# A change to a kernel

A Trainium2 kernel in raw Bass. Each change is traced through the code before it is run; then its result is given, and at the end why.

## The inputs

From the reference program:

~~~python
kernel_name = 'mk_adaln_d2_jaxref_r8_8f4403'
~~~

The reference program's inputs, by name, type and shape:

~~~text
L0_attn_x: float32 [2, 1024, 128]
L0_attn_w_qkv: float32 [384, 128]
L0_attn_w_proj: float32 [128, 128]
L0_attn_b_proj: float32 [128]
L0_attn_lambda_q1: float32 [4]
L0_attn_lambda_k1: float32 [4]
L0_attn_lambda_q2: float32 [4]
L0_attn_lambda_k2: float32 [4]
L0_attn_sub_norm_w: float32 [8]
L0_ffn_Wqkv: float32 [6, 128, 3072]
L0_ffn_q_scale: float32 [6, 64]
L0_ffn_k_scale: float32 [6, 64]
L0_ffn_Wo: float32 [6, 1024, 128]
L0_ffn_ln_g: float32 [6, 128]
L0_ffn_ln_b: float32 [6, 128]
L0_ffn_W1: float32 [6, 128, 682]
L0_ffn_b1: float32 [6, 682]
L0_ffn_W2: float32 [6, 341, 128]
L0_ffn_b2: float32 [6, 128]
L0_c: float32 [2, 128]
L0_wmod: float32 [128, 768]
L1_attn_Wq: float32 [128, 1024]
L1_attn_Wk: float32 [128, 1024]
L1_attn_Wv: float32 [128, 1024]
L1_attn_Wo: float32 [1024, 128]
L1_attn_bo: float32 [128]
L1_ffn_router_indices: int32 [256, 2]
L1_ffn_routing_weights: float32 [256, 8]
L1_ffn_gate_up_proj: float32 [8, 128, 256]
L1_ffn_gate_up_proj_bias: float32 [8, 256]
L1_ffn_down_proj: float32 [8, 128, 128]
L1_ffn_down_proj_bias: float32 [8, 128]
L1_c: float32 [2, 128]
L1_wmod: float32 [128, 768]
~~~

## The kernel

This version passes the check below. Parts that the changes do not touch are left out, as marked.

~~~python
from contextlib import ExitStack
import numpy as np
import concourse.bass as bass
from concourse import mybir
ALU = mybir.AluOpType
ACT = mybir.ActivationFunctionType
AX = mybir.AxisListType
F32 = mybir.dt.float32
BF16 = mybir.dt.bfloat16
I32 = mybir.dt.int32
ds = bass.ds
P = 128
# ... lines 13 to 18 left out
HEADS_B, DH, W = 16, 64, 32
INNER = HEADS_B * DH
# ... lines 21 to 48 left out
def rotary_constants():
    half = np.arange(0, DH, 2, dtype=np.float32)
    inv_freq = (1.0 / np.float32(10000.0) ** (half / np.float32(DH))).astype(np.float32)
# ... lines 52 to 54 left out
    base = ((half + np.float32(0.4 * DH)) / np.float32(1.4 * DH)).astype(np.float32)
# ... lines 56 to 59 left out
    sin[:, :DH // 2] *= -1
    inv = np.float32(1.0) / scale
    table = np.stack([cos * scale, sin * scale, cos * inv, sin * inv]).astype(np.float32)
    return np.ascontiguousarray(table.reshape(4, TILES_PER_BATCH, P, DH).transpose(2, 0, 1, 3))
# ... lines 64 to 66 left out
    before = np.where(k >= a, 0.0, -1e30)
# ... lines 68 to 74 left out
def layer_norm(nc, tag, res, src, dst, scale, shift, groups, width, eps, update=None, staggered=False):
    mean_mat, ident = res["mean_mat"], res["ident"]
    chunks = width // P
    with nc.cleanup_on_exit(), ExitStack() as ctx:
        def sb(name, shape, dt=F32):
            return ctx.enter_context(nc.sbuf_tensor(tag + name, shape, dt))
        def sem(name):
            return nc.alloc_semaphore(tag + name)
        centred = [sb(f"centred{i}", [P, width]) for i in range(2)]
        square = [sb(f"square{i}", [P, width]) for i in range(2)]
        sd = [sb(f"sd{i}", [P, chunks]) for i in range(2)]
        inv_sd = [sb(f"inv_sd{i}", [P, chunks]) for i in range(2)]
        normed = [sb(f"normed{i}", [P, width]) for i in range(2)]
# ... lines 88 to 102 left out
        def _(pe):
            for n, (at, batch) in enumerate(groups):
# ... lines 105 to 107 left out
                pe.matmul(ps_mean[n % 2][:, 0:width], mean_mat[:], src[:, at:at + width], start=True, stop=True).then_inc(mean_ready, 1)
# ... lines 109 to 131 left out
        def _(dve):
            for n, (at, batch) in enumerate(groups):
                if update is None:
                    dve.sem_inc(updated, 1)
                else:
                    other, gain = update
                    dve.scalar_tensor_tensor(out=src[:, at:at + width], in0=other[:, at:at + width], scalar=gain[:, batch:batch + 1],
                                             in1=src[:, at:at + width], op0=ALU.mult, op1=ALU.add).then_inc(updated, 1)
            def centre(n):
# ... lines 141 to 144 left out
                dve.tensor_tensor(centred[n % 2][:], src[:, at:at + width], ps_mean[n % 2][:, 0:width], ALU.subtract).then_inc(centred_ready, 1)
            centre(0)
            for n, (at, batch) in enumerate(groups):
# ... lines 148 to 154 left out
                dve.tensor_tensor(normed[n % 2][:], centred[n % 2][:], ps_spread[n % 2][:, 0:width], ALU.mult).then_inc(normed_ready, 1)
                dve.wait_ge(normed_ready, n + 1)
                if staggered:
                    dve.tensor_scalar(dst[0:64, at:at + width], normed[n % 2][0:64], scale[0:64, batch:batch + 1], shift[0:64, batch:batch + 1],
                                      ALU.mult, ALU.add)
                    dve.tensor_scalar(dst[64:P, at + 1:at + 1 + width], normed[n % 2][64:P], scale[64:P, batch:batch + 1], shift[64:P, batch:batch + 1],
                                      ALU.mult, ALU.add).then_inc(done, 1)
                else:
                    dve.tensor_scalar(dst[:, at:at + width], normed[n % 2][:], scale[:, batch:batch + 1], shift[:, batch:batch + 1],
                                      ALU.mult, ALU.add).then_inc(done, 1)
STATE_GROUPS = [(group_column(n), n // 2) for n in range(GROUPS)]
def load_and_modulate(nc, res, x_in, consts_in, c_in, wmod_in):
    x, ident, mod = res["x"], res["ident"], res["mod"]
    with nc.cleanup_on_exit(), ExitStack() as ctx:
        def sb(name, shape, dt=F32):
            return ctx.enter_context(nc.sbuf_tensor("p_" + name, shape, dt))
        def sem(name):
            return nc.alloc_semaphore("p_" + name)
# ... lines 173 to 238 left out
        def _(dve):
# ... lines 240 to 255 left out
            dve.tensor_scalar(mod[:, :, 1::3, :], raw[:, :, 1::3, :], 1.0, None, ALU.add).then_inc(steps, 1)
# ... lines 257 to 260 left out
            dve.scalar_tensor_tensor(out=mod[:, :, 2::3, :], in0=sign[:], scalar=-1.0, in1=size[:], op0=ALU.add, op1=ALU.mult).then_inc(steps, 1)
def project_maps(nc, res, h, ins):
    ident = res["ident"]
    terms_q, terms_k, v_aug = res["terms_q"], res["terms_k"], res["v_aug"]
    with nc.cleanup_on_exit(), ExitStack() as ctx:
        def sb(name, shape, dt=F32):
            return ctx.enter_context(nc.sbuf_tensor("q_" + name, shape, dt))
        def sem(name):
            return nc.alloc_semaphore("q_" + name)
# ... lines 270 to 298 left out
        def _(sp):
            sp.dma_start(w_rows[:, 0:3, :], ins["L0_attn_w_qkv"].rearrange("(a p) n -> p a n", p=P)).then_inc(loaded, 16)
            sp.dma_start(w_rows[:, 3, :], ins["L0_attn_w_proj"]).then_inc(loaded, 16)
            for i, name in enumerate(("q1", "k1", "q2", "k2")):
# ... lines 303 to 306 left out
            for i, (to, names) in enumerate(((terms_q, TERMS_Q), (terms_k, TERMS_K))):
# ... lines 308 to 311 left out
                for t, name in enumerate(names):
# ... lines 313 to 355 left out
        def _(dve):
# ... lines 357 to 370 left out
            dve.tensor_reduce(lam_sums[:], lam_products[:], AX.X, ALU.add).then_inc(lam_steps, 1)
# ... lines 372 to 374 left out
            dve.tensor_scalar(res["minus_lam"][:], res["minus_lam"][:], -LAMBDA_INIT, None, ALU.add).then_inc(lam_steps, 1)
# ... lines 376 to 378 left out
def join_maps(nc, res):
    x, joined, head_mean, ident = res["x"], res["joined"], res["head_mean"], res["ident"]
    with nc.cleanup_on_exit(), ExitStack() as ctx:
        def sb(name, shape, dt=F32):
            return ctx.enter_context(nc.sbuf_tensor("j_" + name, shape, dt))
        def sem(name):
            return nc.alloc_semaphore("j_" + name)
# ... lines 386 to 426 left out
        def _(dve):
# ... lines 428 to 432 left out
            def join(n):
# ... lines 434 to 439 left out
                dve.scalar_tensor_tensor(out=diff[n % 2][:], in0=mean[n % 2][:, 1], scalar=res["minus_lam"][:, 0:1], in1=mean[n % 2][:, 0],
                                         op0=ALU.mult, op1=ALU.add).then_inc(diff_ready, 1)
# ... lines 442 to 454 left out
            def update(n):
                at = group_column(n)
                dve.wait_ge(gated_ready, n + 1)
                dve.tensor_tensor(x[:, at:at + GROUP], x[:, at:at + GROUP], gated[n % 2][:], ALU.add).then_inc(x_ready, 1)
# ... lines 459 to 537 left out
def attention_maps(nc, res):
    terms_q, terms_k, v_aug, joined, ident = res["terms_q"], res["terms_k"], res["v_aug"], res["joined"], res["ident"]
    ident_b = res["ident_b"]
    with nc.cleanup_on_exit(), ExitStack() as ctx:
# ... lines 542 to 545 left out
        def sem(name):
            return nc.alloc_semaphore("a_" + name)
# ... lines 548 to 680 left out
        def _(pe):
# ... lines 682 to 706 left out
            def weigh(w):
# ... lines 708 to 714 left out
                for place, (side, half) in enumerate(((1, 0), (1, 1), (0, 0), (0, 1))):
# ... lines 716 to 749 left out
        def _(dve):
            for u in range(UNITS * PAIRS_A):
# ... lines 752 to 755 left out
                dve.tensor_reduce(minus_max[p % 2][:, side, 0, qt:qt + 1], ps_max[u % 2][:], AX.X, ALU.max, negate=True).then_inc(max_taken, 1)
def exp_of(n):
    return 2 * (n // 3) + (n % 3 == 2)
def local_blocks(nc, res, wts):
    y, z, ident, ident_b, mean_mat = res["y"], res["z"], res["ident"], res["ident_b"], res["mean_mat"]
    rope_base, band, inner_tile = res["rope_base"], res["band"], res["inner_tile"]
    PAIRS = HEADS_B // 2
    with nc.cleanup_on_exit(), ExitStack() as ctx:
        def sb(name, shape, dt=F32):
            return ctx.enter_context(nc.sbuf_tensor("b_" + name, shape, dt))
        def pb(name, shape, dt=F32):
            return ctx.enter_context(nc.psum_tensor("b_" + name, shape, dt))
        def sem(name):
            return nc.alloc_semaphore("b_" + name)
        w_qkv = sb("w_qkv", [P, 2 * 3 * INNER])
        w_o = sb("w_o", [P, PAIRS, D])
        w_1 = sb("w_1", [P, 2 * MLP])
        w_2 = sb("w_2", [P, 3, D])
        bias_1 = sb("bias_1", [P, 6])
        vecs = sb("vecs", [P, 3])
        head_scale = sb("head_scale", [P, 4, DH])
        rope = sb("rope", [P, 2 * 4 * TILES_PER_BATCH, DH])
        xs = [sb(f"xs{i}", [P, P]) for i in range(2)]
        square_q = sb("square_q", [P, INNER])
        square_k = sb("square_k", [P, INNER])
        rot_q = sb("rot_q", [P, HEADS_B, DH])
        rot_k = sb("rot_k", [P, HEADS_B, DH])
        turned_q = sb("turned_q", [P, HEADS_B, DH])
        turned_k = sb("turned_k", [P, HEADS_B, DH])
        norm2 = sb("norm2", [P, 2 * HEADS_B])
        unused = sb("unused", [P, 1])
        norm = sb("norm", [P, 2 * HEADS_B])
        floored = sb("floored", [P, 2 * HEADS_B])
        inv_norm = sb("inv_norm", [P, 2 * HEADS_B])
        qT = sb("qT", [P, PAIRS, P])
        kT = [sb(f"kT{i}", [P, PAIRS, 2, W + P]) for i in range(2)]
        v = [sb(f"v{i}", [P, INNER]) for i in range(2)]
        v_edge = [sb(f"v_edge{i}", [P, INNER]) for i in range(2)]
        probs = sb("probs", [P, HEADS_B, 2, W])
        row_max = sb("row_max", [P, HEADS_B])
        row_sum = sb("row_sum", [P, HEADS_B])
        inv_sum = sb("inv_sum", [P, HEADS_B])
        packed = sb("packed", [P, HEADS_B, W])
        packed_own = sb("packed_own", [P, HEADS_B, W])
        probsT = sb("probsT", [P, P // W, HEADS_B, W])
        edgeT = sb("edgeT", [P, HEADS_B, W])
        outT = sb("outT", [P, PAIRS, P])
        centred = sb("centred", [P, GROUP])
        square_z = sb("square_z", [P, GROUP])
        sd = sb("sd", [P, GROUP // P])
        inv_sd = sb("inv_sd", [P, GROUP // P])
        scaled = sb("scaled", [P, GROUP])
        xn = sb("xn", [P, 2, GROUP])
        gelu = sb("gelu", [P, 3, GROUP])
        gated = sb("gated", [P, 3, GROUP])
        psQ = pb("psQ", [P, INNER])
        psK = pb("psK", [P, INNER])
        psS = pb("psS", [P, INNER])
        psD = [pb(f"psD{i}", [P, 512]) for i in range(2)]
        ps_gate = [psQ[:, 0:512], psQ[:, 512:1024], psK[:, 0:512]]
        ps_up = [psK[:, 512:1024], psS[:, 0:512], psS[:, 512:1024]]
        ps_norm = [psS[:, 512:1024], psD[1][:]]
        ps_y = [psD[0][:], psK[:, 0:512]]
        zeroed = sem("zeroed")
        w_qkv_in = sem("w_qkv_in")
        w_o_in = sem("w_o_in")
        scales_in = sem("scales_in")
        w_mlp_in = sem("w_mlp_in")
        rope_ready = sem("rope_ready")
        xs_ready = sem("xs_ready")
        q_ready = sem("q_ready")
        k_ready = sem("k_ready")
        v_half = sem("v_half")
        v_held = sem("v_held")
# ... lines 830 to 835 stand in the diff
        inv_norm_ready = sem("inv_norm_ready")
        parts_q_ready = sem("parts_q_ready")
        parts_k_ready = sem("parts_k_ready")
        sum_q_ready = sem("sum_q_ready")
        sum_k_ready = sem("sum_k_ready")
        unit_q_ready = sem("unit_q_ready")
        unit_k_ready = sem("unit_k_ready")
        qT_half = sem("qT_half")
        kT_half = sem("kT_half")
        qT_held = sem("qT_held")
        kT_held = sem("kT_held")
        kT_old = sem("kT_old")
        scores_ready = sem("scores_ready")
        max_ready = sem("max_ready")
        shifted_ready = sem("shifted_ready")
        exp_ready = sem("exp_ready")
        sum_ready = sem("sum_ready")
        inv_sum_ready = sem("inv_sum_ready")
        probs_ready = sem("probs_ready")
        packed_ready = sem("packed_ready")
        packed_own_ready = sem("packed_own_ready")
        back_placed = sem("back_placed")
        own_placed = sem("own_placed")
        out_half = sem("out_half")
        outT_held = sem("outT_held")
        wo_ready = sem("wo_ready")
        z_ready = sem("z_ready")
        mean_ready = sem("mean_ready")
        centred_ready = sem("centred_ready")
        square_z_ready = sem("square_z_ready")
        var_ready = sem("var_ready")
        sd_ready = sem("sd_ready")
        inv_sd_ready = sem("inv_sd_ready")
        spread_ready = sem("spread_ready")
        scaled_ready = sem("scaled_ready")
        xn_ready = sem("xn_ready")
        gate_ready = sem("gate_ready")
        up_ready = sem("up_ready")
        gelu_ready = sem("gelu_ready")
        gated_ready = sem("gated_ready")
        mlp_ready = sem("mlp_ready")
        y_ready = sem("y_ready")
        T8 = TILES_PER_BATCH
        LAST = DEPTH - 1
        TABLES = 4 * T8
        def tile_at(b, s, lag):
            return (b * T8 + s - lag) % TILES if isinstance(s, int) else b * T8 + s - lag
        def column(t):
            return t * P + t // T8 + 1
        def first_half(l, b):
            return isinstance(l, int) and l == 0 and b == 0
        def stream(eng, step, middle=None, mlp=None):
            def half(l, b, first=False):
                step(l, b, 0, 0, (0,) if first else (0, 1, 2))
                at = l * TILES + b * T8
                if first:
                    step(l, b, 1, 1, (0, 1))
                else:
                    step(l, b, 1, 1, (0, 1, 2), (l - 1 + b, 1 - b, at))
                if middle:
                    middle(l, b)
                if mlp and not first:
                    mlp(l - 1 + b, 1 - b, at + 2, at)
                with eng.Fori(1, T8 // 2) as turn:
                    step(l, b, 2 * turn, 0, (0, 1, 2))
                    step(l, b, 2 * turn + 1, 1, (0, 1, 2))
            half(0, 0, True)
            half(0, 1)
            with eng.Fori(1, LAST) as l:
                half(l, 0)
                half(l, 1)
# ... lines 907 to 914 left out
        def _(sp):
# ... lines 916 to 923 left out
            def load_scales(l):
                for i, name in ((0, "q_scale"), (2, "k_scale")):
                    row = wts[name][ds(l, 1)]
                    sp.dma_start(head_scale[:, i, :], row.to_broadcast([P, DH])).then_inc(scales_in, 16)
                    sp.dma_start(head_scale[:, i + 1, 0:DH // 2], row[:, DH // 2:DH].to_broadcast([P, DH // 2])).then_inc(scales_in, 16)
                    sp.dma_start(head_scale[:, i + 1, DH // 2:DH], row[:, 0:DH // 2].to_broadcast([P, DH // 2])).then_inc(scales_in, 16)
            def load_mlp(l):
                sp.dma_start(w_1[:], wts["W1"][ds(l, 1)].rearrange("o p n -> p (o n)")).then_inc(w_mlp_in, 16)
                w2 = wts["W2"][ds(l, 1)].rearrange("o m n -> (o m) n")
                for c, (lo, size) in enumerate(CHUNKS):
                    sp.dma_start(w_2[0:size, c, :], w2[lo:lo + size, :]).then_inc(w_mlp_in, 16)
                for half in range(2):
                    b1 = wts["b1"][ds(l, 1)].rearrange("o n -> (o n)")
                    for c, (lo, size) in enumerate(CHUNKS):
                        sp.dma_start(bias_1[0:size, 3 * half + c:3 * half + c + 1],
                                     b1[half * MLP + lo:half * MLP + lo + size].rearrange("(p o) -> p o", o=1)).then_inc(w_mlp_in, 16)
                for i, name in enumerate(("ln_g", "ln_b", "b2")):
# ... lines 941 to 948 left out
                    if 2 in lags:
                        sp.wait_ge(out_half, 2 * (T - 1))
                    sp.dma_start(edgeT[P - W:P], packed[0:W]).then_inc(back_placed, 16)
                    for j in range(1, P // W):
                        sp.dma_start(probsT[W * j - W:W * j, j], packed[W * j:W * j + W]).then_inc(back_placed, 16)
                    sp.wait_ge(packed_own_ready, T)
                    for j in range(P // W):
                        sp.dma_start(probsT[W * j:W * j + W, j], packed_own[W * j:W * j + W]).then_inc(own_placed, 16)
                if b == 0 and not isinstance(s, int) and not (isinstance(l, int) and l == LAST):
                    load_qkv_part(l + 1, (l + 1) % 2, s - 2)
            def middle(l, b):
                if b == 1:
                    return
                start = isinstance(l, int) and l == 0
                if not start:
                    sp.wait_ge(wo_ready, TILES * l)
                    load_o(l)
                    sp.wait_ge(y_ready, GROUPS * l)
                    load_mlp(l)
                else:
                    sp.wait_ge(rope_ready, 4)
                if not (isinstance(l, int) and l == LAST):
                    load_scales(l + 1)
            load_qkv(0, 0)
            load_scales(0)
            load_o(0)
            load_mlp(0)
            sp.wait_ge(zeroed, 9)
            stream(sp, step, middle)
        @block.gpsimd
        def _(pool):
            pool.memset(kT[0][:], 0.0).then_inc(zeroed, 1)
            pool.memset(kT[1][:], 0.0).then_inc(zeroed, 1)
            pool.memset(v[1][:], 0.0).then_inc(zeroed, 1)
            pool.memset(probsT[:], 0.0).then_inc(zeroed, 1)
            pool.memset(edgeT[:], 0.0).then_inc(zeroed, 1)
            for i in range(2):
                pool.memset(v_edge[i][:], 0.0).then_inc(zeroed, 1)
            pool.wait_ge(zeroed, 7)
            for b in range(BATCHES):
                pool.memset(y[64:P, column(b * T8):column(b * T8) + 1], 0.0).then_inc(zeroed, 1)
            pool.wait_ge(zeroed, 9)
            def tokens_of(t, par):
                pool.tensor_copy(xs[par][:], y[:, ds(column(t), P)]).then_inc(xs_ready, 1)
            def tables(l):
                pool.wait_ge(scales_in, 16 * 6 * (l + 1))
                for i in range(4):
                    pool.tensor_tensor(rope[:, ds(l % 2 * TABLES + i * T8, T8), :], rope_base[:, i],
                                       head_scale[:, i:i + 1, :].to_broadcast([P, T8, DH]), ALU.mult).then_inc(rope_ready, 1)
            def middle(l, b):
                if b == 1 and not (isinstance(l, int) and l == LAST):
                    tables(l + 1)
            def step(l, b, s, par, lags, ahead=None):
                T = l * TILES + b * T8 + s
                def add(rot, turned, parts, added):
                    pool.wait_ge(parts, 2 * T + 2)
                    pool.tensor_tensor(turned[:], rot[:], turned[:], ALU.add).then_inc(added, 1)
                def unit(rot, turned, added, ready, used, lo):
                    pool.wait_ge(added, T + 1)
                    pool.wait_ge(inv_norm_ready, T + 1)
                    pool.wait_ge(used, 2 * T)
                    pool.tensor_tensor(rot[:], turned[:], inv_norm[:, lo:lo + HEADS_B].unsqueeze(2).to_broadcast([P, HEADS_B, DH]),
                                       ALU.mult).then_inc(ready, 1)
                if 2 in lags:
                    if 0 in lags:
                        after_tables = b == 1 and not isinstance(s, int) and not (isinstance(l, int) and l == LAST)
                        pool.wait_ge(rope_ready, 4 * (l + 2) if after_tables else 4 * (l + 1))
                if 0 in lags:
                    if 1 in lags:
                        pool.wait_ge(v_half, 2 * T)
                    if not isinstance(s, int):
# ... lines 1020 to 1025 stand in the diff
                if 1 in lags:
                    pool.wait_ge(inv_sum_ready, T)
                    for c in range(2):
                        pool.tensor_tensor(probs[:, :, c, :], probs[:, :, c, :],
                                           inv_sum[:].unsqueeze(2).to_broadcast([P, HEADS_B, W]), ALU.mult).then_inc(probs_ready, 1)
                if 0 in lags:
                    pool.wait_ge(sum_k_ready, T + 1)
                    for half in range(2):
                        heads = slice(8 * half, 8 * half + 8)
                        pool.wait_ge(inv_norm_ready, T + 1)
                        pool.wait_ge(kT_half, 2 * T)
                        pool.tensor_tensor(rot_k[:, heads], turned_k[:, heads],
                                           inv_norm[:, HEADS_B + 8 * half:HEADS_B + 8 * half + 8].unsqueeze(2).to_broadcast([P, 8, DH]),
                                           ALU.mult).then_inc(unit_k_ready, 1)
            tokens_of(0, 0)
            tables(0)
            stream(pool, step, middle)
        @block.scalar
        def _(act):
            act.wait_ge(zeroed, 9)
            def norm_start(l, b, n):
                G = l * GROUPS + 2 * b + n
                act.wait_ge(centred_ready, G + 1)
                act.wait_ge(var_ready, G)
                act.activation(square_z[:], centred[:], ACT.Square).then_inc(square_z_ready, 1)
            def norm_end(l, b, n):
                G = l * GROUPS + 2 * b + n
                act.wait_ge(var_ready, G + 1)
                act.activation(sd[:], ps_norm[n][:, 0:4], ACT.Sqrt, bias=res["eps"][:, 0:1]).then_inc(sd_ready, 1)
                act.wait_ge(scaled_ready, G + 1)
                act.activation(xn[:, n, :], scaled[:], ACT.Identity, bias=vecs[:, 1:2]).then_inc(xn_ready, 1)
            def step(l, b, s, par, lags, ahead=None):
                T = l * TILES + b * T8 + s
                if 1 in lags:
                    act.wait_ge(scores_ready, T - 1)
                    act.wait_ge(kT_held, 4 * (T - 1))
                    act.activation(kT[1 - par][:, :, :, 0:W].rearrange("p a s k -> p (a s) k"),
                                   kT[par][:, :, :, P:P + W].rearrange("p a s k -> p (a s) k"),
                                   ACT.Copy, scale=inner_tile[:, ds(tile_at(b, s, 1), 1)]).then_inc(kT_old, 1)
                    for half in range(2):
                        act.wait_ge(qT_half, 2 * (T - 1) + half + 1)
                        act.activation(qT[:, 4 * half:4 * half + 4, :].rearrange("p a b -> p (a b)"), psD[half][:], ACT.Copy).then_inc(qT_held, 1)
                if 0 in lags:
                    act.wait_ge(q_ready, T + 1)
                    act.wait_ge(norm2_ready, 2 * T)
                    act.activation(square_q[:], psQ[:], ACT.Square).then_inc(square_q_ready, 1)
                    act.wait_ge(k_ready, T + 1)
                    act.activation(square_k[:], psK[:], ACT.Square).then_inc(square_k_ready, 1)
                if 1 in lags:
                    for half in range(2):
                        act.wait_ge(kT_half, 2 * (T - 1) + half + 1)
                        for side in range(2):
                            rows = slice(64 * side, 64 * side + 64)
                            act.activation(kT[1 - par][rows, 4 * half:4 * half + 4, side, W:W + P],
                                           psD[half][rows, :].rearrange("p (a b) -> p a b", b=P), ACT.Copy).then_inc(kT_held, 1)
                if 0 in lags:
                    act.wait_ge(norm2_ready, 2 * T + 2)
                    act.wait_ge(floored_ready, T)
                    act.activation(norm[:], norm2[:], ACT.Sqrt).then_inc(norm_ready, 1)
                def out_copy(half):
                    act.wait_ge(wo_ready, T - 2)
                    act.wait_ge(out_half, 2 * (T - 2) + half + 1)
                    act.activation(outT[:, 4 * half:4 * half + 4, :].rearrange("p a b -> p (a b)"), psD[half][:], ACT.Copy).then_inc(outT_held, 1)
                if 1 in lags:
                    act.activation(unused[:], res["eps"][:, 0:1], ACT.Exp)
                if 2 in lags:
                    out_copy(0)
                    out_copy(1)
                if 1 in lags:
                    act.wait_ge(shifted_ready, T)
                    act.activation(probs[:], probs[:], ACT.Exp, scale=QK_SCALE).then_inc(exp_ready, 1)
                if ahead:
# ... lines 1098 to 1108 left out
            def mlp(l, b, begun, ended):
                for n in range(2):
                    G = l * GROUPS + 2 * b + n
                    act.wait_ge(gated_ready, 3 * G)
                    for c, (lo, size) in enumerate(CHUNKS):
# ... lines 1114 to 1120 left out
        def _(pe):
# ... lines 1122 to 1138 left out
            def step(l, b, s, par, lags, ahead=None):
# ... lines 1140 to 1143 left out
                def turn(src, unit, parts, held, done):
                    for half in range(2):
                        pe.wait_ge(unit, parts * (T - 1) + half % parts + 1)
# ... lines 1147 to 1152 left out
                def project(ps, ready, used, squared, lo):
                    pe.wait_ge(used, 2 * T)
                    pe.wait_ge(squared, T)
                    for half in range(2):
                        last_mm = pe.matmul(ps[:, 512 * half:512 * half + 512], xs[par][:],
                                            w_qkv[:, ds(w_at + lo + 512 * half, 512)], start=True, stop=True)
                    last_mm.then_inc(ready, 1)
                if 1 in lags:
# ... lines 1161 to 1163 left out
                    turn(rot_q, unit_q_ready, 1, None, qT_half)
                if 0 in lags:
                    pe.wait_ge(xs_ready, T + 1)
                    project(psQ, q_ready, parts_q_ready, square_q_ready, 0)
                    if 2 in lags:
                        pe.wait_ge(y_ready, GROUPS * l + 2 * b - (2 if isinstance(s, int) else 0))
                    project(psK, k_ready, parts_k_ready, square_k_ready, INNER)
                if 1 in lags:
                    turn(rot_k, unit_k_ready, 2, qT_held, kT_half)
# ... lines 1173 to 1189 left out
                if 2 in lags:
# ... lines 1191 to 1198 left out
                    for half in range(2):
                        for pair in range(4 * half, 4 * half + 4):
                            for side in range(2):
# ... lines 1202 to 1204 left out
                                pe.matmul(psD[half][rows, at:at + P].rearrange("p (j w) -> p j w", w=W), v[par][:, DH * head:DH * head + DH], probsT[:, :, head, :],
                                          start=(pair % 4 == 0), stop=False, skip_group_check=True)
                        for pair in range(4 * half, 4 * half + 4):
                            for side in range(2):
# ... lines 1209 to 1211 left out
                                last_mm = pe.matmul(psD[half][rows, at:at + W], v_edge[par][:, DH * head:DH * head + DH], edgeT[:, head, :],
# ... lines 1213 to 1222 left out
                            pe.wait_ge(outT_held, 2 * (T - 2) + half + 1)
                        elif 1 in lags:
                            pe.wait_ge(kT_held, 4 * T)
                        pe.matmul(psD[half][:], xs[par][:], w_qkv[:, ds(w_at + 2 * INNER + 512 * half, 512)],
                                  start=True, stop=True).then_inc(v_half, 1)
                if ahead:
                    variance(ahead[0], ahead[1], 0)
                if 2 in lags:
                    if not isinstance(s, int):
                        pe.wait_ge(w_o_in, 16 * (l + 1))
                    pe.wait_ge(outT_held, 2 * (T - 1))
                    if 1 in lags:
                        pe.wait_ge(shifted_ready, T)
                    else:
                        pe.wait_ge(z_ready, T - 2)
                    for pair in range(PAIRS):
                        last_mm = pe.matmul(psS[:, 0:P], w_o[:, pair, :], outT[:, pair, :], start=(pair == 0), stop=(pair == PAIRS - 1))
                    last_mm.then_inc(wo_ready, 1)
                if ahead:
                    spread(ahead[0], ahead[1], 0)
            def mlp(l, b, begun, ended):
                pe.wait_ge(w_mlp_in, 16 * 13 * (l + 1))
                pe.wait_ge(z_ready, ended)
                pe.wait_ge(outT_held, 2 * ended)
                pe.wait_ge(v_held, 2 * begun)
                pe.wait_ge(square_q_ready, begun)
                pe.wait_ge(square_k_ready, begun)
                pe.wait_ge(parts_q_ready, 2 * begun)
                pe.wait_ge(parts_k_ready, 2 * begun)
                for n in range(2):
                    G = l * GROUPS + 2 * b + n
                    pe.wait_ge(xn_ready, G + 1)
                    for c, (lo, size) in enumerate(CHUNKS):
                        if n > 0:
                            pe.wait_ge(gelu_ready, 3 * (G - 1) + c + 1)
                        pe.matmul(ps_gate[c][0:size, :], w_1[:, MLP + lo:MLP + lo + size], xn[:, n, :], start=True, stop=True).then_inc(gate_ready, 1)
                    if n == 0:
                        mean(l, b, 1, ended)
                    for c, (lo, size) in enumerate(CHUNKS):
                        if c == 2 and n == 0:
                            variance(l, b, 1)
                        if n > 0:
                            pe.wait_ge(gated_ready, 3 * (G - 1) + c + 1)
                        pe.matmul(ps_up[c][0:size, :], w_1[:, lo:lo + size], xn[:, n, :], start=True, stop=True).then_inc(up_ready, 1)
                    if n > 0:
                        pe.wait_ge(gelu_ready, 3 * G + 3)
                    for c, (lo, size) in enumerate(CHUNKS):
                        pe.wait_ge(gated_ready, 3 * G + c + 1)
                        last_mm = pe.matmul(ps_y[n], w_2[0:size, c, :], gated[0:size, c, :], start=(c == 0), stop=(c == 2))
                        if c == 0 and n == 0:
                            spread(l, b, 1)
                    last_mm.then_inc(mlp_ready, 1)
            stream(pe, step, None, mlp)
        @block.vector
        def _(dve):
            dve.wait_ge(zeroed, 9)
            def centre(l, b, n):
                G = l * GROUPS + 2 * b + n
                at = group_column(2 * b + n)
                dve.wait_ge(mean_ready, G + 1)
                dve.wait_ge(scaled_ready, G)
                dve.wait_ge(square_z_ready, G)
                dve.tensor_tensor(centred[:], z[:, at:at + GROUP], ps_norm[n], ALU.subtract).then_inc(centred_ready, 1)
            def invert(l, b, n):
                G = l * GROUPS + 2 * b + n
                dve.wait_ge(sd_ready, G + 1)
                dve.wait_ge(spread_ready, G)
                dve.reciprocal(inv_sd[:], sd[:]).then_inc(inv_sd_ready, 1)
            def scale(l, b, n):
                G = l * GROUPS + 2 * b + n
                dve.wait_ge(spread_ready, G + 1)
                dve.wait_ge(xn_ready, G)
# ... lines 1295 to 1301 stand in the diff
                def rotary_sin(ps, turned, parts, tab):
                    swapped = ps[:].rearrange("p (h s d) -> p h s d", s=2, d=DH // 2)[:, :, ::-1, :]
                    table = rope[:, ds(l % 2 * TABLES + (tab + 1) * T8 + s, 1), :].to_broadcast([P, HEADS_B, DH]).rearrange("p h (s d) -> p h s d", s=2)
                    dve.tensor_tensor(turned[:].rearrange("p h (s d) -> p h s d", s=2), swapped, table, ALU.mult).then_inc(parts, 1)
                def squared_norm(squares, squared, lo):
                    dve.wait_ge(squared, T + 1)
                    dve.tensor_reduce(norm2[:, lo:lo + HEADS_B], squares[:].rearrange("p (h d) -> p h d", d=DH), AX.X, ALU.add).then_inc(norm2_ready, 1)
# ... lines 1309 to 1318 stand in the diff
                    scores = psS[:].rearrange("p (h k) -> p h k", k=2 * W)
                    dve.tensor_reduce(row_max[:], scores, AX.X, ALU.max).then_inc(max_ready, 1)
                if 1 in lags:
                    dve.wait_ge(max_ready, T)
                    if 2 in lags:
                        dve.wait_ge(packed_own_ready, T - 1)
                    rows = probs[:].rearrange("p h c k -> p h (c k)")
                    dve.tensor_tensor(rows, scores, row_max[:].unsqueeze(2).to_broadcast([P, HEADS_B, 2 * W]), ALU.subtract).then_inc(shifted_ready, 1)
                if 0 in lags:
                    dve.wait_ge(norm_ready, T + 1)
                    dve.tensor_scalar(floored[:], norm[:], NORM_FLOOR, None, ALU.max).then_inc(floored_ready, 1)
# ... lines 1330 to 1336 stand in the diff
                if 1 in lags:
                    dve.wait_ge(exp_ready, T)
                    dve.tensor_reduce(row_sum[:], rows, AX.X, ALU.add).then_inc(sum_ready, 1)
                    dve.wait_ge(sum_ready, T)
                    if 2 in lags:
                        dve.wait_ge(probs_ready, 2 * (T - 1))
                    dve.reciprocal(inv_sum[:], row_sum[:]).then_inc(inv_sum_ready, 1)
                if 0 in lags:
                    rotary_sin(psK, turned_k, parts_k_ready, 2)
                    dve.wait_ge(parts_k_ready, 2 * T + 2)
                    dve.tensor_tensor(turned_k[:], rot_k[:], turned_k[:], ALU.add).then_inc(sum_k_ready, 1)
                def add_projection():
                    dve.wait_ge(wo_ready, T - 1)
                    at = column(tile_at(b, s, 2))
                    dve.tensor_tensor(z[0:64, ds(at, P)], y[0:64, ds(at, P)], psS[0:64, 0:P], ALU.add)
                    dve.tensor_tensor(z[64:P, ds(at + 1, P)], y[64:P, ds(at + 1, P)], psS[64:P, 0:P], ALU.add).then_inc(z_ready, 1)
                if ahead:
                    add_projection()
                    invert(ahead[0], ahead[1], 0)
                if 1 in lags:
                    dve.wait_ge(probs_ready, 2 * T - 1)
                    if 2 in lags:
                        dve.wait_ge(back_placed, 64 * (T - 1))
                    dve.transpose(packed[:], probs[:, :, 0, :]).then_inc(packed_ready, 1)
                    if 2 in lags and not ahead:
                        add_projection()
                    dve.wait_ge(probs_ready, 2 * T)
                    if 2 in lags:
                        dve.wait_ge(own_placed, 64 * (T - 1))
                    dve.transpose(packed_own[:], probs[:, :, 1, :]).then_inc(packed_own_ready, 1)
                    if ahead:
                        scale(ahead[0], ahead[1], 0)
                elif ahead:
                    scale(ahead[0], ahead[1], 0)
                elif 2 in lags:
                    add_projection()
            def mlp(l, b, begun, ended):
                for n in range(2):
                    G = l * GROUPS + 2 * b + n
                    if n == 0:
                        centre(l, b, 1)
                    dve.wait_ge(mlp_ready, G)
                    for c, (lo, size) in enumerate(CHUNKS):
                        dve.wait_ge(up_ready, 3 * G + c + 1)
                        dve.wait_ge(gelu_ready, 3 * G + c + 1)
                        dve.scalar_tensor_tensor(out=gated[0:size, c, :], in0=ps_up[c][0:size, :], scalar=bias_1[0:size, c:c + 1],
                                                 in1=gelu[0:size, c, :], op0=ALU.add, op1=ALU.mult).then_inc(gated_ready, 1)
                    if n == 0:
                        invert(l, b, 1)
                        scale(l, b, 1)
                    dve.wait_ge(mlp_ready, G + 1)
                    at = group_column(2 * b + n)
                    to = at if isinstance(l, int) and l == LAST else at + 1
                    dve.scalar_tensor_tensor(out=y[0:64, at:at + GROUP], in0=ps_y[n][0:64], scalar=vecs[0:64, 2:3], in1=z[0:64, at:at + GROUP],
                                             op0=ALU.add, op1=ALU.add)
                    dve.scalar_tensor_tensor(out=y[64:P, to:to + GROUP], in0=ps_y[n][64:P], scalar=vecs[64:P, 2:3], in1=z[64:P, at + 1:at + 1 + GROUP],
                                             op0=ALU.add, op1=ALU.add).then_inc(y_ready, 1)
            stream(dve, step, None, mlp)
def linear_attention(nc, res, h, wts, before):
    x, ident, causal, mod = res["x"], res["ident"], res["causal"], res["mod"]
    PAIRS = HEADS_C // 2
    AUG = DH + 1
    with nc.cleanup_on_exit(), ExitStack() as ctx:
        def sb(name, shape, dt=F32):
            return ctx.enter_context(nc.sbuf_tensor("c_" + name, shape, dt))
        def pb(name, shape, dt=F32):
            return ctx.enter_context(nc.psum_tensor("c_" + name, shape, dt))
        def sem(name):
            return nc.alloc_semaphore("c_" + name)
        w_q = sb("w_q", [P, INNER])
        w_k = sb("w_k", [P, INNER])
# ... lines 1408 to 1418 left out
        attn = [sb(f"attn{i}", [P, HEADS_C, DH]) for i in range(2)]
# ... lines 1420 to 1424 left out
        with nc.Block() as loads:
            @loads.sync
            def _(sp):
                for i, (to, name) in enumerate(((w_q, "L1_attn_Wq"), (w_k, "L1_attn_Wk"), (w_v, "L1_attn_Wv"))):
# ... lines 1429 to 1472 left out
        def _(pool):
# ... lines 1474 to 1477 left out
            def step(eng, turn, par, lags, steady):
                g = 2 * turn + par
                if 2 in lags:
                    eng.wait_ge(gated_ready, g - 1)
                    at = column(turn - 1, par)
                    eng.tensor_tensor(x[:, ds(at, P)], x[:, ds(at, P)], gated[:], ALU.add).then_inc(x_ready, 1)
            peeled(step)(pool)
        @block.tensor
        def _(pe):
            def step(eng, turn, par, lags, steady):
                g = 2 * turn + par
                prev = 1 - par
                for j in range(4):
                    if 1 in lags:
# ... lines 1492 to 1496 left out
                        for i in range(4):
                            pair, side = 2 * j + i // 2, i % 2
                            rows = slice(DH * side, DH * side + DH)
# ... lines 1500 to 1542 left out
                if 1 in lags:
# ... lines 1544 to 1546 left out
                    for half in range(2):
                        eng.wait_ge(attn_ready, 4 * (g - 1) + 3 + half)
                        for head in range(8):
                            pair, side = divmod(head, 2)
                            lo = DH * (8 * half + head)
                            last_mm = eng.matmul(ps_out[half][DH * side:DH * side + DH, AUG * pair:AUG * pair + AUG],
                                                 k[prev][:, lo:lo + DH], v[prev][:, 8 * half + head, :], start=True, stop=True)
# ... lines 1554 to 1563 left out
        def _(act):
            act.wait_ge(ones_set, 2)
            def step(eng, turn, par, lags, steady):
                g = 2 * turn + par
                for j in range(4):
                    if 0 in lags and j == 3:
                        if steady:
                            eng.wait_ge(state_ready, 2 * (g - 1))
                        for half in range(2):
                            eng.wait_ge(proj_ready, 8 * g + 7 + half)
                            eng.activation(v[par][:, 8 * half:8 * half + 8, 0:DH], ps_proj[half][:].rearrange("p (h e) -> p h e", e=DH), ACT.Copy).then_inc(v_held, 1)
# ... lines 1575 to 1585 left out
        def _(dve):
# ... lines 1587 to 1589 left out
            def normalise(eng, T, j, par):
                eng.wait_ge(out_ready, 4 * T + j + 1)
                sums = ps_out[j % 2][:, 0:4 * AUG].rearrange("p (h e) -> p h e", e=AUG)
                eng.reciprocal(inv[j % 2][:], sums[:, :, DH]).then_inc(inv_ready, 1)
                eng.wait_ge(inv_ready, 4 * T + j + 1)
                eng.tensor_tensor(attn[par][:, 4 * j:4 * j + 4, :], sums[:, :, 0:DH],
                                  inv[j % 2][:].unsqueeze(2).to_broadcast([P, 4, DH]), ALU.mult).then_inc(attn_ready, 1)
            def step(eng, turn, par, lags, steady):
# ... lines 1598 to 1604 left out
                for j in range(4):
# ... lines 1606 to 1615 left out
                    if 0 in lags and j < 3:
# ... lines 1617 to 1622 left out
                        for half in range(2):
                            eng.wait_ge(proj_ready, 8 * g + 2 * j + half + 1)
                            cols = slice(4 * half, 4 * half + 4)
                            if j == 0:
                                eng.tensor_scalar(qT[par][:, cols, :].rearrange("p a b -> p (a b)"), ps_proj[half][:], 0.0, FLOOR_C, ALU.max, ALU.add).then_inc(q_held, 1)
                            elif j == 1:
                                eng.tensor_scalar(kT[par][:, cols, :].rearrange("p a b -> p (a b)"), ps_proj[half][:], 0.0, FLOOR_C, ALU.max, ALU.add).then_inc(kT_held, 1)
                            else:
                                eng.tensor_scalar(k[par][:, 512 * half:512 * half + 512], ps_proj[half][:], 0.0, FLOOR_C, ALU.max, ALU.add).then_inc(k_held, 1)
                if 1 in lags:
                    normalise(eng, T, 3, prev)
                    for half in range(2):
                        eng.wait_ge(state_ready, 2 * T + half + 1)
                        for side in range(2):
                            rows = slice(DH * side, DH * side + DH)
                            to = state[prev][rows, 4 * half:4 * half + 4, side, :]
                            eng.tensor_tensor(to, to, ps_out[half][rows, 0:4 * AUG].rearrange("p (a e) -> p a e", e=AUG), ALU.add).then_inc(state_added, 1)
            peeled(step)(dve)
def experts(nc, res, h, wts, before):
# ... lines 1642 to 1644 left out
    with nc.cleanup_on_exit(), ExitStack() as ctx:
# ... lines 1646 to 1649 left out
        def sem(name):
            return nc.alloc_semaphore("d_" + name)
# ... lines 1652 to 1757 left out
        def _(dve):
# ... lines 1759 to 1769 left out
            dve.tensor_tensor(weight[:], picked[:, :, 0, :], picked[:, :, 1, :], ALU.add).then_inc(router_steps, 3)
# ... lines 1771 to 1773 left out
            for e in range(EXPERTS):
# ... lines 1775 to 1778 left out
                dve.tensor_scalar(gate[s][:], ps_gate[s][:], bias[:, 0, e:e + 1], LIMIT, ALU.add, ALU.min).then_inc(gate_held, 1)
                dve.wait_ge(up_ready, e + 1)
                dve.tensor_scalar(up[s][:], ps_up[s][:], bias[:, 1, e:e + 1], LIMIT, ALU.add, ALU.min).then_inc(up_held, 1)
# ... lines 1782 to 1787 left out
                dve.tensor_scalar(up1[s][:], up[s][:], -LIMIT, 1.0, ALU.max, ALU.add).then_inc(up1_ready, 1)
# ... lines 1789 to 1793 left out
            dve.scalar_tensor_tensor(out=x[:, tokens], in0=ps_out[:], scalar=res["mod"][:, 1, 5, 0:1], in1=x[:, tokens],
                                     op0=ALU.mult, op1=ALU.add).then_inc(x_ready, 1)
def store(nc, res, out):
    x, ident = res["x"], res["ident"]
    with nc.cleanup_on_exit(), ExitStack() as ctx:
        rows = [ctx.enter_context(nc.sbuf_tensor(f"o_rows{n}", [P, 4, D], F32)) for n in range(GROUPS)]
        ps_rows = [ctx.enter_context(nc.psum_tensor(f"o_ps_rows{n}", [P, 4, D], F32)) for n in range(GROUPS)]
        turned = nc.alloc_semaphore("o_turned")
# ... lines 1802 to 1823 left out
def build(nc, ins, consts, out):
    terms_q = nc.dram_tensor("terms_q", [MAPS, HD_A * TERMS, N], BF16).ap()
    terms_k = nc.dram_tensor("terms_k", [MAPS, HD_A * TERMS, N], BF16).ap()
    with ExitStack() as ctx:
        def sb(name, shape, dt=F32):
            return ctx.enter_context(nc.sbuf_tensor(name, shape, dt))
        res = {
# ... lines 1831 to 1835 left out
            "rope_base": sb("rope_base", [P, 4, TILES_PER_BATCH, DH]), "band": sb("band", [P, TILES, 2 * W], BF16),
# ... lines 1837 to 1893 left out
~~~

## The check

Each version is built for the chip and then run in the instruction-level simulator with its race detector on. The run must end, and the outputs must be finite and agree with the reference within bounds. A version can fail by a data race, a semaphore race, a deadlock, NaN or inf, wrong values, a read of memory that it has not written, or a refusal by the build. The simulator fills memory that was never written with NaN and refuses most reads of bytes that still belong to an earlier tile. The race detector takes semaphore waits and drains, with what follows from them, as order. Queue order serves between TensorE's matmuls and transposes, except in the row-tile case below; on another engine it does not order a compute instruction's write after an earlier compute instruction's read, whatever the distance. It also counts as data races, when nothing orders them, two engines on one PSUM bank and 32-partition quadrant, reads included; two matmuls from different row tiles of one tiling mode into one bank and quadrant; and two Pool instructions in which different Q7 cores both read or both write the same 16 partitions, the cores being counted from each operand's start partition. A wait on an engine's compute instruction covers its earlier compute instructions. Most reads of SBUF or PSUM bytes last written under another tensor's name are refused, padding included.

## Change 1, to the kernel above

~~~diff
--- before.py
+++ after.py
@@ -830,6 +830,7 @@
         v_edge_in = sem("v_edge_in")
         square_q_ready = sem("square_q_ready")
         square_k_ready = sem("square_k_ready")
+        square_q_folded = sem("square_q_folded")
         norm2_ready = sem("norm2_ready")
         norm_ready = sem("norm_ready")
         floored_ready = sem("floored_ready")
@@ -1020,6 +1021,11 @@
                         pool.wait_ge(y_ready, GROUPS * l + 2 * b)
                     elif 2 in lags:
                         pool.wait_ge(y_ready, GROUPS * l + 2 * b - 2)
+                    squares = square_q[:].rearrange("p (h d) -> p h d", d=DH)
+                    pool.wait_ge(square_q_ready, T + 1)
+                    for n, width in enumerate((32, 16)):
+                        pool.tensor_tensor(squares[:, :, 0:width], squares[:, :, 0:width], squares[:, :, width:2 * width], ALU.add).then_inc(square_q_folded, 1)
+                        pool.wait_ge(square_q_folded, 2 * T + n + 1)
                     add(rot_q, turned_q, parts_q_ready, sum_q_ready)
                     tokens_of((b * T8 + s + 1) % TILES, 1 - par)
                     unit(rot_q, turned_q, sum_q_ready, unit_q_ready, qT_half, 0)
@@ -1295,7 +1301,8 @@
                 dve.scalar_tensor_tensor(out=scaled[:], in0=centred[:], scalar=vecs[:, 0:1], in1=ps_norm[n], op0=ALU.mult, op1=ALU.mult).then_inc(scaled_ready, 1)
             def step(l, b, s, par, lags, ahead=None):
                 T = l * TILES + b * T8 + s
-                def rotary_cos(ps, rot, parts, halfT, tab):
+                def rotary_cos(ps, rot, projected, parts, halfT, tab):
+                    dve.wait_ge(projected, T + 1)
                     dve.wait_ge(halfT, 2 * T)
                     dve.tensor_tensor(rot[:], ps[:].rearrange("p (h d) -> p h d", d=DH),
                                       rope[:, ds(l % 2 * TABLES + tab * T8 + s, 1), :].to_broadcast([P, HEADS_B, DH]), ALU.mult).then_inc(parts, 1)
@@ -1309,10 +1316,11 @@
                 if isinstance(s, int) and s == 0 and b == 0 and 0 in lags:
                     dve.wait_ge(rope_ready, 4 * (l + 1))
                 if 0 in lags:
+                    rotary_cos(psQ, rot_q, q_ready, parts_q_ready, qT_half, 0)
+                    rotary_sin(psQ, turned_q, parts_q_ready, 0)
                     dve.wait_ge(norm_ready, T)
-                    squared_norm(square_q, square_q_ready, 0)
-                    rotary_cos(psQ, rot_q, parts_q_ready, qT_half, 0)
-                    rotary_sin(psQ, turned_q, parts_q_ready, 0)
+                    dve.wait_ge(square_q_folded, 2 * T + 2)
+                    dve.tensor_reduce(norm2[:, 0:HEADS_B], square_q[:].rearrange("p (h d) -> p h d", d=DH)[:, :, 0:16], AX.X, ALU.add).then_inc(norm2_ready, 1)
                     squared_norm(square_k, square_k_ready, HEADS_B)
                 if 1 in lags:
                     dve.wait_ge(scores_ready, T)
@@ -1330,7 +1338,7 @@
                     dve.wait_ge(floored_ready, T + 1)
                     dve.wait_ge(unit_k_ready, 2 * T)
                     dve.reciprocal(inv_norm[:], floored[:]).then_inc(inv_norm_ready, 1)
-                    rotary_cos(psK, rot_k, parts_k_ready, kT_half, 2)
+                    rotary_cos(psK, rot_k, k_ready, parts_k_ready, kT_half, 2)
                 if ahead:
                     dve.wait_ge(w_mlp_in, 16 * 13 * (ahead[0] + 1))
                     centre(ahead[0], ahead[1], 0)
~~~

### Trace

1. The diff, hunk by hunk.
 - Hunk 1 adds the semaphore `square_q_folded` in `local_blocks`.
 - Hunk 2, in Pool's `step` under lag 0: a wait on `square_q_ready` T+1, then two in-place folds of `square_q`, columns 0:32 += 32:64 and 0:16 += 16:32 of each head. Each increments `square_q_folded`, followed by a wait for 2T+n+1.
 - Hunk 3 gives Vector's `rotary_cos` a `projected` semaphore and a wait for it at T+1.
 - Hunk 4, in Vector's `step`: the cosine and sine reads of `psQ` move ahead of the squared norm. The reduce of `square_q` takes 16 columns per head and waits for `square_q_folded` 2T+2 instead of `square_q_ready` T+1.
 - Hunk 5 passes `k_ready` to the `psK` call.

2. Hunk 1: is the semaphore written by one engine only? Only Pool increments it, in queue order, twice per tile. After tile T the count is 2T+2. The chip has 256 semaphores per core, of which some are reserved. The printed names here come to roughly seventy, allocated under `cleanup_on_exit`, so one more is small. A wait can be met only by Pool's own in-order increments.

3. Hunk 2, legality: `square_q` is `sb("square_q", [P, INNER])` in SBUF, fp32. The view `p (h d) -> p h d` keeps partitions on dim 0 with 16 heads of 64. Slices 0:32, 32:64, 0:16 and 16:32 all have matching shapes [128, 16, 32] or [128, 16, 16]. Pool touches no PSUM. Its operands all start at partition 0, so core k keeps partitions 16k to 16k+15 in both folds and no two cores share partitions.

4. Hunk 2, order among the folds. T=0: wait `square_q_ready` 1, fold one gives 1, wait 1, fold two gives 2, wait 2. Middle, T=5: wait 6; counts 11, wait 11; 12, wait 12. The last tile follows the same formula. Fold two reads 16:32, written by fold one, behind the wait on fold one's count. The first write follows the Scalar Square through `square_q_ready`, and all 64 columns are filled by it.

5. Does Scalar overwrite `square_q` for tile T+1 while Pool or Vector still uses tile T? Scalar runs `act.wait_ge(norm2_ready, 2 * T)` with the new T, so both Vector reductions of the previous tile are complete. The `square_q` reduction followed `square_q_folded` 2T+2 of that tile, which covers both folds. This buffer is ordered.

6. Values: 64 squares fold to 32, then 16, and the reduce sums columns 0:16. The total equals the sum of all 64, apart from rounding order. The write to `norm2[:, 0:HEADS_B]` still follows `dve.wait_ge(norm_ready, T)`, so Scalar's Sqrt of the previous tile has read it.

7. Could the new waits form a cycle? Vector at tile T now needs Pool's folds, before which Pool waits for `rope_ready`, `v_half` 2T and a `y_ready` count.
 - `v_half` 2T is reached by PE in tile T-1's step; the printed waits directly in front of it name `outT_held` or `kT_held` 4T (with its own T), lagging counts.
 - At T=0 the only gate in Pool's step is `square_q_ready` 1, from Scalar, whose step needs only `q_ready` 1 and `norm2_ready` 0. Vector's own read does not hold Scalar up.
 - `y_ready` in the `Fori` turns is `GROUPS * l + 2 * b`, raised by `mlp`, which Vector runs before that loop; in the peeled step it is two fewer.
 No cycle appears in the printed lines. Some of PE's waits are left out.

8. Hunk 3 and 4, `psQ`: who reads it, and when? PE fills both halves and increments `q_ready`. Scalar then runs
 `act.wait_ge(q_ready, T + 1)`, `act.wait_ge(norm2_ready, 2 * T)`, `act.activation(square_q[:], psQ[:], ACT.Square)`.
 Vector now runs `dve.wait_ge(projected, T + 1)` with `q_ready`, `dve.wait_ge(halfT, 2 * T)`, then the multiply reading `ps[:]`, which is all of `psQ`.

9. Is the Vector read ordered with the Scalar read? Before the change, `squared_norm(square_q, square_q_ready, 0)` came first on Vector. Its wait for `square_q_ready` T+1 put the cosine read behind the Square. That wait has gone from Vector. Its successor, `square_q_folded` 2T+2, carries the same fact through Pool, but it stands after both rotary instructions.

10. Run T=0. PE raises `q_ready` to 1. Scalar's waits are 1 and 0; it starts the Square over [128, 1024] fp32, which is 4096 bytes per partition, two banks, all four quadrants. Vector's waits are `zeroed` 9, `rope_ready` 4, `q_ready` 1 and `qT_half` 0. `rope_ready` comes from Pool's tables and says nothing of Scalar. Vector then reads the same two banks. Neither engine waits for the other: Scalar's `norm2_ready` is 0, and Vector has no wait on `square_q_ready` or on anything after it.

11. Run a middle tile, T=5. Scalar: `q_ready` 6, `norm2_ready` 10, both available after tile 4's norms. Vector: `q_ready` 6, `qT_half` 10, which concerns tile 4's transposes. Again nothing joins tile 5's Square with tile 5's cosine or sine read. The pair is unordered on every tile.

12. Do two reads count? The PSUM page of the Trainium skill says that Scalar and Vector reads of one bank and quadrant at once raise `PSUM_COLLISION`, reads against reads included, with wrong data returned. The check names two engines on one bank and quadrant, reads included, as a data race.

13. Hunk 5, `psK`: is the same hole there? `rotary_cos(psK, ...)` stands after `squared_norm(square_k, square_k_ready, HEADS_B)`, whose wait for `square_k_ready` T+1 covers Scalar's read of `psK`. The `k_ready` wait adds nothing but harms nothing. `rot_q` and `turned_q` reuse is still gated by `qT_half` 2T, after PE has read the unit vectors that Pool made from them.

14. Weighing: the `square_q` fold is sound in order and arithmetic, and no hang is visible. The lost order between Scalar's Square and Vector's rotary reads of `psQ` is present from tile 0 and does not depend on the schedule, since no wait chain joins them. The forecast is a data race, a PSUM bank conflict on `psQ`, as the first failure.

Verdict before the run: it fails with a data race (chance of passing: 4 in 100).

### Result

The version failed with a data race.

~~~text
PsumBankConflict: PSUM bank conflict (core 0): DVE READ(b_psQ) and the earlier Activation READ(b_psQ) both use PSUM bank 0, partitions 0-31, and nothing orders them: the earlier instruction is Activation instruction #808 and engine DVE is only synchronized with Activation instructions through #807.
Prior Instruction I-12765 : ACT Activation wait:S[b_norm2_ready]>=0 out=[dt.float32@b_square_q_set:[[1024, 128], [1, 1024]]] in=[dt.float32@b_psQ_set:[[1024, 128], [1, 1024]], 0, 1, 0] func=ActivationFunctionType.Square  update:S[b_square_q_ready]++1
Current Instruction I-18469 : DVE TensorTensor wait:S[b_qT_half]>=0 out=[dt.float32@b_rot_q_set:[[1024, 128], [1, 1024]]] in=[dt.float32@b_psQ_set:[[1024, 128], [1, 1024]], dt.float32@b_rope_set:[[4096, 128], [0, 16], [1, 64]]] op=AluOpType.mult  update:S[b_parts_q_ready]++1
~~~

## Trying a fix

Steps 9 to 11 already found this fault. The message's Activation #808 is the `Square` of `b_psQ`, the DVE TensorTensor is the cosine read, and synchronization only through #807 is the missing wait for `square_q_ready`. The repair can restore that wait before both rotary reads.

~~~diff
--- before.py
+++ after.py
@@ -1317,5 +1317,5 @@
                     dve.wait_ge(rope_ready, 4 * (l + 1))
                 if 0 in lags:
-                    rotary_cos(psQ, rot_q, q_ready, parts_q_ready, qT_half, 0)
+                    rotary_cos(psQ, rot_q, square_q_ready, parts_q_ready, qT_half, 0)
                     rotary_sin(psQ, turned_q, parts_q_ready, 0)
                     dve.wait_ge(norm_ready, T)
~~~

Waiting for `square_q_ready` T+1 puts both `psQ` reads behind the Square, which itself follows `q_ready` T+1. The Square needs only `norm2_ready` 2T, already reached by Vector in the previous tile, so no cycle arises. The next Square waits for the reduce, hence for this wait too, which keeps the semaphore counts ordered. Pool's folds stay chained on both sides. Remaining risk lies in left-out lines and in a hidden stall behind Pool's earlier waits; it looks small. Chance of passing: 91 in 100.

The patched version passed the check.

The run confirms that the one changed argument closes the fault and exposes no second one in the simulator; the patched version was not run on a chip. It cures the fault and gives up the overlap of Vector's `psQ` reads with the Square. Folds and reordering stay. The forecast's "needs only `norm2_ready` 2T" is false: `q_ready` T+1 and, under lag 1, Scalar's earlier waits such as `scores_ready` also precede the Square.

## Why change 1 failed

The deciding rule is stated by the check and the message: two engines on one PSUM bank and quadrant need an order, reads included. Before change 1, `dve.wait_ge(squared, T + 1)` inside `squared_norm` protected the rotary reads that followed it.

The Trainium skill's PSUM page reports that overlapping Scalar and Vector reads raise `PSUM_COLLISION` and mostly return wrong data. Both reads start from the same `q_ready`, so harm on a chip is likely; not run.

The trace in hindsight. Steps 9 and 10 decided it, and they hold.

Step 2 is false in "roughly seventy": the semaphore names printed in `local_blocks` come to 60 with the new one. That is still below the 256 on the core, of which some are reserved.

Step 7's finding of no cycle rested partly on left-out PE waits. The patched version keeps the folds and passes, which settles that doubt for the simulator and bears out steps 4 to 6 on fold order, buffer reuse and values.

To carry over. When a consumer is moved ahead of another instruction on its engine, list the waits that instruction carried. If it accesses PSUM, check that every other engine's access to that bank and quadrant, reads included, is still ordered before it or after it. The producer's semaphore alone does not order two engines that both wait only for it.
